# A change to a kernel

A Trainium2 kernel in raw Bass. Each change is traced through the code before it is run; then its result is given, and at the end why.

## The inputs

From the reference program:

~~~python
kernel_name = 'mk_adj_resnorm_d4_adj_128_6c685b'
~~~

The reference program's inputs, by name, type and shape:

~~~text
x: float32 [16, 1024, 128]
adj: float32 [16, 1024, 1024]
nodemask: int32 [16, 1024]
L0_gnn_U: float32 [128, 128]
L1_gnn_Wv: float32 [128, 128]
L1_gnn_bv: float32 [128]
L1_gnn_Wk: float32 [128, 128]
L1_gnn_bk: float32 [128]
L1_gnn_Wq: float32 [128, 128]
L1_gnn_bq: float32 [128]
L2_gnn_W: float32 [128, 128]
L2_gnn_a: float32 [4, 64]
L3_gnn_Wr1: float32 [128, 128]
L3_gnn_Wx1: float32 [128, 128]
L3_gnn_b1: float32 [128]
L3_gnn_g1: float32 [128]
L3_gnn_be1: float32 [128]
L3_gnn_Wr2: float32 [128, 128]
L3_gnn_Wx2: float32 [128, 128]
L3_gnn_b2: float32 [128]
L3_gnn_g2: float32 [128]
L3_gnn_be2: float32 [128]
L3_gnn_Wr3: float32 [128, 128]
L3_gnn_Wx3: float32 [128, 128]
L3_gnn_b3: float32 [128]
L3_gnn_g3: float32 [128]
L3_gnn_be3: float32 [128]
L3_gnn_Wl: float32 [384, 128]
L3_gnn_bl: float32 [128]
~~~

## The kernel

This version passes the check below. Parts that the changes do not touch are left out, as marked.

~~~python
from contextlib import ExitStack
import concourse.bass as bass
from concourse import mybir
G, N, D = 16, 1024, 128
P = 128
T = N // P
HALF = N // 2
HEADS = 4
DH = D // HEADS
EPS = 1e-5
BIG = 9.0e15
CLAMP = 9.0e13
SLOPE = 0.2
W32 = 32
CH = N // W32
# ... lines 16 to 29 stand in the diff
def counts(uses):
    return {kind: uses.count(kind) for kind in uses}
def earlier_use(uses, n, slots=SLOTS):
    if n >= slots:
        return n - slots, False
    return max(m for m in range(len(uses)) if m % slots == n % slots), True
def number(uses, n):
    return uses[:n].count(uses[n])
def layers_0_to_2(nc, S):
# ... lines 39 to 41 left out
    V, A, PE, GP = nc.vector, nc.scalar, nc.tensor, nc.gpsimd
    x, adj, mask_rows, U0, Wv, bv, Wk, bk, Wq, bq, W2, a2 = S.inputs_0_to_2
    dilated, x3_dram, h_dram = S.dilated, S.x3_dram, S.h_dram
    ident, ident16, row0, eps_t = S.ident, S.ident16, S.row0, S.eps_t
    ctx = ExitStack()
    with ctx:
        def sb(name, shape, dt):
            return ctx.enter_context(nc.sbuf_tensor(name, shape, dt))
        def sem(name):
            return ctx.enter_context(nc.semaphore(name))
# ... lines 52 to 54 left out
        u0 = sb("u0", [P, D], f32)
        wt = sb("wt", [P, 4, D], f32)
        wext = sb("wext", [P, D + 2 * HEADS], f32)
        ablk = sb("ablk", [P, 2 * HEADS], f32)
        wab = sb("wab", [P, HEADS, P], f32)
# ... lines 60 to 82 stand in the diff
        odn = sb("odn", [P, T], f32)
        cden = sb("cden", [P, T], f32)
        stats = sb("stats", [P, T, 6], f32)
        mv = sb("mv", [P, T, 2], f32)
        std = sb("std", [P, T], f32)
        shift = sb("shift", [P, T], f32)
# ... lines 89 to 93 left out
        comb = sb("comb", [P, 2, T, 33], f32)
# ... lines 95 to 97 left out
        bias = sb("bias", [P, QB, CH], f32)
# ... lines 99 to 110 left out
        num, even_up, big, first, last, after = (small[:, i, :] for i in range(6))
# ... lines 112 to 123 left out
        ps = ctx.enter_context(nc.psum_tensor("ps", [P, SLOTS, N], f32))
        s_const = sem("const_ready")
        s_turn = sem("gpsimd_waited")
        s_w = sem("weights_loaded")
        s_wt = sem("weights_transposed")
        s_wtc = sem("weights_copied")
        s_wa = sem("wa_in_psum")
        s_wac = sem("wa_copied")
# ... lines 132 to 138 stand in the diff
        s_std = sem("std_ready")
# ... lines 140 to 146 stand in the diff
        s_gmax = sem("src_max_everywhere")
        s_sc = sem("exponents_ready")
        s_ex = sem("exponentials_ready")
        s_va = sem("values_weighted")
        s_vb = sem("value_rest_ready")
        s_vh = sem("value_part_rounded")
# ... lines 153 to 157 left out
        s_hT = sem("x3t_stored")
        s_M = sem("dilation_loaded")
# ... lines 160 to 165 stand in the diff
        @block.sync
        def _(sp):
            for i, w in enumerate((Wv, Wk, Wq, W2)):
                sp.dma_start(wload[:, i, :], w).then_inc(s_w, 16)
            sp.dma_start(u0[:, :], U0).then_inc(s_w, 16)
# ... lines 171 to 173 left out
            sp.dma_start(bvrow[0:1, :], bv.rearrange("(o d) -> o d", o=1)).then_inc(s_w, 16)
            for h in range(HEADS):
# ... lines 176 to 197 stand in the diff
        def _(gp):
            GP.memset(bvrow[:, :], 0.0)
            GP.memset(ablk[:, :], 0.0)
# ... lines 201 to 207 left out
            gp.drain()
# ... lines 209 to 213 left out
            gp.drain()
            for q in range(4):
# ... lines 216 to 218 left out
                gp.drain()
# ... lines 220 to 222 left out
                gp.drain()
            GP.tensor_copy(ident16[:, :], ident[:, :])
            GP.tensor_scalar(bigI[:, :], ident[:, :], BIG, None, ALU.mult)
            gp.drain().then_inc(s_const, 1)
            def wait(semaphore, value):
                gp.wait_ge(semaphore, value)
                gp.sem_inc(s_turn, 1)
            def load_adj(b, par, first_one=False):
                if not first_one:
                    gp.wait_ge(s_used, (b - 1) * TILES2)
                gp.dma_start(adjb[par][:, :, :], adj[b].rearrange("(t p) c -> p t c", p=P)).then_inc(s_adj[par], 16)
            def load_dilation(half):
                for q in range(4):
                    for g in range(QB):
# ... lines 237 to 239 left out
                        gp.dma_start(mrow_i[32 * q:32 * q + 32, g, :], mask_rows[b]).then_inc(s_M, 16)
            def store_dilation(half):
                gp.wait_ge(s_dil, half + 1)
                for q in range(4):
                    for g in range(QB):
                        b = GROUP * half + QB * q + g
                        gp.dma_start(dilated[b].rearrange("(s r) c -> r s c", r=W32),
                                     M[32 * q:32 * q + 32, :, g, :]).then_inc(s_Mst, 16)
# ... lines 248 to 263 stand in the diff
                        GP.tensor_tensor(sgn[:, i, :], sgn[:, i, :], adjb[par][:, i, :], ALU.mult)
                        gp.drain().then_inc(s_ind, 1)
                if more:
                    load_adj(b + 2, par)
# ... lines 268 to 279 left out
        def _(pe):
            pe.wait_ge(s_const, 1)
            pe.wait_ge(s_w, 16 * 16)
            for i in range(4):
                PE.transpose(ps[:, 0, P * i:P * i + P], wload[:, i, :], ident[:, :])
            pe.drain().then_inc(s_wt, 1)
# ... lines 286 to 316 stand in the diff
                        o = slot()
                    r = 256 * (i % 4)
                    for j in range(T):
                        w = adjb[par][:, j, P * i:P * i + P]
                        PE.matmul(o[:, r:r + 129], w, y3[:, 0, j, :], start=(j == 0), stop=False)
                        PE.matmul(o[:, r:r + 128], w, y3[:, 1, j, 0:D], start=False, stop=False)
# ... lines 323 to 330 stand in the diff
                    for c in range(2):
                        ins = PE.matmul(o[:, HALF * c:HALF * c + HALF], wt[:, w, :], xT[:, HALF * c:HALF * c + HALF],
                                        start=True, stop=True)
                    ins.then_inc(full[kind], 1)
                o = slot()
                for t in range(T):
                    PE.matmul(o[:, P * t:P * t + P], xT[:, P * t:P * t + P], wt[:, 0, :], start=True, stop=False)
                    ins = PE.matmul(o[:, P * t:P * t + P], row0[:, :], bvrow[:, :], start=False, stop=True)
                ins.then_inc(full["v"], 1)
                pe.wait_ge(read["q"], nth(b, 1))
                pe.wait_ge(read["k"], nth(b, 1))
                def scores(i):
                    o = slot()
                    for c in range(2):
# ... lines 345 to 347 left out
                        ins = PE.matmul(o[:, cols], qT[:, P * i:P * i + P], kT[:, cols], start=False, stop=True)
                    ins.then_inc(full["s"], 1)
                scores(0)
                scores(1)
                for i in range(T):
                    o = slot()
                    pe.wait_ge(s_clamped, nth(b, T, i))
                    for j in range(T):
                        ins = PE.transpose(o[:, P * j:P * j + P], pN[:, i % 2, P * j:P * j + P], ident[:, :])
                    ins.then_inc(full["t"], 1)
# ... lines 358 to 361 left out
                    if i == 0:
                        pe.wait_ge(read["v"], nth(b, 1))
# ... lines 364 to 371 stand in the diff
                    if t == 0:
                        pe.wait_ge(read["x2t"], nth(b, 1))
                    r = 256 * (t % 4)
                    ins = PE.matmul(o[:, r:r + D + 2 * HEADS], xT[:, P * t:P * t + P], wext[:, :], start=True, stop=True)
                    if t % 4 == 3:
                        ins.then_inc(full["wh"], 1)
                def dst_scores(h):
                    o = slot()
                    for c in range(2):
                        ins = PE.matmul(o[:, HALF * c:HALF * c + HALF], wab[:, h, :], xT[:, HALF * c:HALF * c + HALF],
                                        start=True, stop=True)
                    ins.then_inc(full["sj"], 1)
                def head(h):
# ... lines 385 to 391 stand in the diff
                            pe.wait_ge(s_ind, nth(b, HEADS * TP, TP * h + i))
                        else:
                            pe.wait_ge(s_indv, nth(b, HEADS * (T - TP), (T - TP) * h + i - TP))
                        for j in range(T):
                            for s in range(3):
                                ins = PE.matmul(o[:, P * j:P * j + 66], sgn[:, i, P * j:P * j + P], vs[:, i, s, h, :],
# ... lines 398 to 430 stand in the diff
            A.copy(wt[:, :, :], ps[:, 0, 0:4 * P].rearrange("p (i d) -> p i d", i=4))
            A.copy(wext[:, 0:D], wload[:, 3, :])
            act.drain().then_inc(s_wtc, 1)
            act.wait_ge(s_wa, 1)
            A.copy(wext[:, D:D + 2 * HEADS], ps[:, 1, 0:2 * HEADS])
            act.drain()
# ... lines 437 to 473 stand in the diff
                    act.wait_ge(s_nmx, nth(b, T, i))
                    A.activation(pN[:, i % 2, :], ps[:, uses_of_s[i] % RING, :], ACT.Exp, bias=mx[:, 1, i:i + 1])\
                        .then_inc(read["s"], 1)
                exponentials(0)
                for i in range(T):
                    if i + 1 < T:
                        exponentials(i + 1)
# ... lines 481 to 525 stand in the diff
            V.memset(fl[:, :], 0.0)
# ... lines 527 to 556 left out
            def ranks(t):
                for g in range(QB):
                    V.tensor_tensor_scan(rank[:, g, :], M[:, t, g, :], M[:, t, g, :], 0.0, ALU.add, ALU.max)
                v.drain()
# ... lines 561 to 573 stand in the diff
                v.drain()
            def within_window(t):
# ... lines 576 to 608 left out
                    to_flag(e1[:, :, :])
# ... lines 610 to 615 stand in the diff
                def scan():
                    ranks(t)
                def remove():
                    removed(t)
                def check():
# ... lines 621 to 628 left out
                def update():
                    V.tensor_tensor(M32[:, t, :, :], M32[:, t, :, :], rm32[:, :, :], ALU.bitwise_xor)
                    v.drain()
                    for op in (0, 1):
                        for g in range(QB):
                            cols = M32[:, :, g, bass.ds(t * (W32 // 4), W32 // 4)]
                            hit = hit32[:, g, :].rearrange("p (s c) -> p s c", s=CH)
                            lost = rmT32[:, g, :].rearrange("p (s c) -> p s c", s=CH)
                            if op == 0:
                                V.tensor_tensor(hit, cols, lost, ALU.bitwise_and)
# ... lines 639 to 699 stand in the diff
                    V.scalar_tensor_tensor(xn[:, i, :], o[:, 0:D], cden[:, i:i + 1], xn[:, i, :], ALU.mult, ALU.add)\
# ... lines 701 to 703 left out
                for i in range(T):
                    if i + 2 < T:
                        row_max(i + 2)
# ... lines 707 to 718 stand in the diff
                V.tensor_tensor(sc[:, 2], wh[:, :, D + HEADS:D + 2 * HEADS], top, ALU.add)
# ... lines 720 to 725 left out
                whh = wh[:, :, 0:D].rearrange("p t (h c) -> p t h c", h=HEADS)
                for e in range(2):
                    V.tensor_tensor(va[:, :, :, 33 * e:33 * e + DH], whh, ex[:, e].unsqueeze(3).broadcast_to([P, T, HEADS, DH]),
# ... lines 729 to 734 stand in the diff
                        V.tensor_tensor(sgn[:, i, :], sgn[:, i, :], adjb[par][:, i, :], ALU.mult).then_inc(s_indv, 1)
# ... lines 736 to 745 stand in the diff
                    v.drain()
                    V.tensor_tensor(comb[:, 0], comb[:, 0], comb[:, 1], ALU.add)
# ... lines 748 to 750 left out
                    V.tensor_tensor(comb[:, 0, :, 0:DH], comb[:, 0, :, 0:DH],
# ... lines 752 to 764 stand in the diff
                v.drain()
# ... lines 766 to 776 stand in the diff
    ALU, ACT, AX = mybir.AluOpType, mybir.ActivationFunctionType, mybir.AxisListType
    V, A, PE, GP = nc.vector, nc.scalar, nc.tensor, nc.gpsimd
    mask_tiles, blocks, Wl, bl = S.inputs_3
    ident, ident16, row0, eps_t = S.ident, S.ident16, S.row0, S.eps_t
    L = len(blocks)
    ctx = ExitStack()
    with ctx:
        def sb(name, shape, dt):
            return ctx.enter_context(nc.sbuf_tensor(name, shape, dt))
        def sem(name):
            return ctx.enter_context(nc.semaphore(name))
# ... lines 788 to 801 left out
        rest = sb("rest3", [P, T, D], f32)
# ... lines 803 to 805 left out
        y3 = sb("y33", [P, 3, T, D + 1], bf16)
        rden = sb("rden3", [P, T], f32)
# ... lines 808 to 814 left out
        stats = sb("stats3", [P, T, 6], f32)
        mv = sb("mv3", [P, T, 2], f32)
        std = sb("std3", [P, T], f32)
        ps = ctx.enter_context(nc.psum_tensor("ps3", [P, SLOTS, N], f32))
        cn = counts(USES_SAGE)
        full = {k: sem(f"sage_{k}_in_psum") for k in cn}
        read = {k: sem(f"sage_{k}_read") for k in cn}
        s_w = sem("sage_weights_loaded")
        s_ad = [sem(f"dilated{i}_loaded") for i in range(2)]
        s_adt = [sem(f"adt{i}_loaded") for i in range(2)]
        s_adts = [sem(f"adt{i}_stored") for i in range(2)]
        s_hin = [sem(f"h{i}_loaded") for i in range(2)]
        s_hs = [sem(f"h{i}_stored") for i in range(2)]
        s_parts = sem("sage_y_parts_ready")
# ... lines 829 to 836 left out
        s_pin = [sem(f"final{i}_loaded") for i in range(2)]
        s_pp = sem("projection_in_psum")
        s_pr = sem("projection_read")
        s_var = sem("final_variance_ready")
        s_std = sem("final_std_ready")
        s_out = sem("out_ready")
        s_st = [sem(f"out{i}_stored") for i in range(2)]
        def nth(g, count, i=0):
            return g * count + (i + 1)
# ... lines 846 to 855 left out
        def _(sp):
# ... lines 857 to 867 left out
            for l in range(L):
                def graph(b, par, peeled):
                    g = b + l * G
                    if l > 0:
                        sp.wait_ge(full["agg"], (g - 1) * cn["agg"])
                        sp.dma_start(adt[par][:, :, :], S.adt_dram[b]).then_inc(s_adt[par], 16)
                    if l > 0 or not peeled:
                        sp.wait_ge(full["yz"], (g - 1) * cn["yz"])
                    sp.dma_start(hin[par][:, 0, :], S.h_dram[l, b]).then_inc(s_hin[par], 16)
                    if not peeled:
                        store(g - 2, b - 2, par)
                def store(g, b, par):
                    if l == 0:
                        sp.wait_ge(read["adt"], nth(g, cn["adt"], T - 1))
                        sp.dma_start(S.adt_dram[b], adt[par][:, :, :]).then_inc(s_adts[par], 16)
                    sp.wait_ge(read["rt"], nth(g, 1))
                    sp.dma_start(S.h_dram[l + 1, b], hout[par][:, :]).then_inc(s_hs[par], 16)
# ... lines 885 to 913 left out
            def graph(b, par, peeled):
                if not peeled:
                    gp.wait_ge(full["adt"], (b - 1) * cn["adt"])
                gp.dma_start(ad[par][:, :, :], S.dilated[b].rearrange("(t p) c -> p t c", p=P)).then_inc(s_ad[par], 16)
# ... lines 918 to 928 left out
                    def slot():
                        n = at[0]
                        at[0] += 1
                        m, before = earlier_use(uses, n)
                        kind = uses[m]
                        if not before:
                            pe.wait_ge(read[kind], nth(g, cn[kind], number(uses, m)))
                        elif not (isinstance(b, int) and b == 0):
                            pe.wait_ge(read[kind], nth(g - 1, cn[kind], number(uses, m)))
                        return ps[:, slot_of(n), :]
# ... lines 939 to 1003 left out
                def graph(b, par, peeled):
                    g = b + l * G
                    if l == 0:
                        if not peeled:
                            act.wait_ge(s_adts[par], even(b - 2, par))
                        for j in range(T):
                            act.wait_ge(full["adt"], nth(b, cn["adt"], j))
                            A.copy(adt[par][:, j, :], ps[:, j % SLOTS, :]).then_inc(read["adt"], 1)
                    act.wait_ge(s_ss, nth(g, 1))
                    A.activation(nrm[:, :], ss[:, :], ACT.Sqrt).then_inc(s_nrm, 1)
                    if l > 0 or not peeled:
                        act.wait_ge(s_hs[par], even(g - 2, par))
                    act.wait_ge(full["rt"], nth(g, 1))
                    o = ps[:, (len(uses) - 1) % SLOTS, :]
                    A.activation(hout[par][:, :], o, ACT.Copy, accum_out=sums[:, 0, bass.ds(b, 1)])
                    A.activation(junk[:, :], o, ACT.Square, accum_out=sums[:, 1, bass.ds(b, 1)])
                    act.drain().then_inc(read["rt"], 1)
# ... lines 1021 to 1141 left out
def build(nc, S):
    f32, bf16, u8 = mybir.dt.float32, mybir.dt.bfloat16, mybir.dt.uint8
    S.dilated = nc.dram_tensor("dilated", [G, N, N], u8, kind="Internal").ap()
    S.adt_dram = nc.dram_tensor("adt_dram", [G, P, T, N], bf16, kind="Internal").ap()
    S.x3_dram = nc.dram_tensor("x3_dram", [G, N, D], f32, kind="Internal").ap()
    S.h_dram = nc.dram_tensor("h_dram", [4, G, D, N], f32, kind="Internal").ap()
    with ExitStack() as ctx:
        S.ident = ctx.enter_context(nc.sbuf_tensor("ident", [P, P], f32))
        S.ident16 = ctx.enter_context(nc.sbuf_tensor("ident16", [P, P], bf16))
        S.row0 = ctx.enter_context(nc.sbuf_tensor("row0", [P, P], f32))
        S.eps_t = ctx.enter_context(nc.sbuf_tensor("eps_t", [P, 1], f32))
        S.zeroed = ctx.enter_context(nc.semaphore("bias_rows_zeroed"))
# ... lines 1154 to 1177 left out
    S = SimpleNamespace(out=out)
    S.inputs_0_to_2 = [ap[n] for n in ["x", "adj", "mask_rows"] + _NAMES[3:12]]
    S.inputs_3 = (ap["mask_tiles"], [[ap[f"L3_gnn_{w}{l}"] for w in ("Wr", "Wx", "b", "g", "be")] for l in (1, 2, 3)],
                  ap["L3_gnn_Wl"], ap["L3_gnn_bl"])
# ... lines 1182 to 1184 left out
~~~

## The check

Each version is built for the chip and then run in the instruction-level simulator with its race detector on. The run must end, and the outputs must be finite and agree with the reference within bounds. A version can fail by a data race, a semaphore race, a deadlock, NaN or inf, wrong values, a read of memory that it has not written, or a refusal by the build. The simulator fills memory that was never written with NaN and refuses most reads of bytes that still belong to an earlier tile.

## Change 1, to the kernel above

~~~diff
--- before.py
+++ after.py
@@ -16,14 +16,17 @@
 QB = 2
 GROUP = 4 * QB
 MAGIC = 8388608.0
-USES = ["xt", "y", "agg", "agg", "x1t", "q", "k", "v", "s", "s"]
+USES_FIRST = ["xt", "y", "agg", "agg"]
+_LAYER_1 = ["x1t", "q", "k", "v", "s", "s"]
 for _i in range(T):
-    USES += ["t"] + (["s"] if _i + 2 < T else []) + ["o"]
-USES += ["x2t", "wh", "wh", "sj", "qa", "qa", "qa", "qa", "sj", "sj", "sj", "x3t"]
+    _LAYER_1 += ["t"] + (["s"] if _i + 2 < T else []) + ["o"]
+USES_LAST = _LAYER_1 + ["x2t", "wh", "wh", "sj", "qa", "sj", "qa", "sj", "qa", "sj", "qa", "x3t"]
+USES = _LAYER_1 + ["x2t", "wh", "wh", "sj"] + USES_FIRST + ["qa", "sj", "qa", "sj", "qa", "sj", "qa", "x3t"]
 RING = 3
 HEAD_SLOT = 3
+FILL = (2, 2, 2, 1)
 TILES2 = HEADS * T
-TP = 5
+TP = 4
 USES_SAGE = ["adt"] * T + ["yz", "yz", "agg", "agg", "rt"]
 USES_SAGE_LATER = ["yz", "yz", "agg", "agg", "rt"]
 SLOTS = 4
@@ -60,23 +63,22 @@
         bqk = sb("bqk", [P, 2], f32)
         bvrow = sb("bvrow", [P, D], f32)
         adjb = [sb(f"adj{i}", [P, T, N], bf16) for i in range(2)]
-        x_in = sb("x_in", [P, T, D], f32)
-        xn = sb("xn", [P, T, D], f32)
-        xT = sb("xT", [P, N], f32)
+        xns = [sb(f"xn{i}", [P, T, D], f32) for i in range(2)]
+        xTs = [sb(f"xT{i}", [P, N], f32) for i in range(2)]
         pN = sb("pN", [P, 2, N], f32)
         wload = pN[:, 0, 0:4 * D].rearrange("p (i d) -> p i d", i=4)
-        pT_qa = sb("pT_qa", [P, 2 * T * HEADS * 33], f32)
+        pT_qa = sb("pT_qa", [P, HEADS * T * 66], f32)
         pT = pT_qa[:, 0:2 * N].rearrange("p (i j c) -> p i j c", i=2, j=T)
-        qa = pT_qa[:, :].rearrange("p (e t h c) -> p e t h c", e=2, t=T, h=HEADS)
+        qa = pT_qa[:, :].rearrange("p (h t c) -> p h t c", h=HEADS, t=T)
         qT = sb("qT", [P, N], f32)
         kT = sb("kT", [P, N], f32)
+        y3 = pN[:, :, :].rearrange("p i c -> p (i c)").bitcast(bf16)[:, 0:3 * T * (D + 1)]\
+            .rearrange("p (s t c) -> p s t c", s=3, t=T)
+        y_rest = kT[:, :].rearrange("p (t c) -> p t c", t=T)
+        agg = qT[:, :].rearrange("p (t c) -> p t c", t=T)
         vo = sb("vo", [P, T, D + 1], f32)
-        parts = sb("parts", [P, T * 3 * HEADS * 66], bf16)
-        vs = parts[:, :].rearrange("p (t s h c) -> p t s h c", t=T, s=3, h=HEADS)
-        y3 = parts[:, 0:3 * T * 129].rearrange("p (s t c) -> p s t c", s=3, t=T)
-        va_all = sb("va", [P, T * HEADS * 66], f32)
-        va = va_all[:, :].rearrange("p (t h c) -> p t h c", t=T, h=HEADS)
-        rest = va_all[:, 0:N].rearrange("p (t c) -> p t c", t=T)
+        vs = sb("vs", [P, T, 3, HEADS, 66], bf16)
+        va = sb("va", [P, T, HEADS, 66], f32)
         wh = sb("wh", [P, T, D + 2 * HEADS], f32)
         sgn = sb("sgn", [P, T, N], bf16)
         rden = sb("rden", [P, T], f32)
@@ -132,7 +134,7 @@
         full = {k: sem(f"{k}_in_psum") for k in counts(USES)}
         read = {k: sem(f"{k}_read") for k in counts(USES)}
         s_adj = [sem(f"adj{i}_loaded") for i in range(2)]
-        s_x = sem("x_loaded")
+        s_x = [sem(f"x{i}_loaded") for i in range(2)]
         s_parts = sem("y_parts_ready")
         s_aggd = sem("degrees_inverted")
         s_var = sem("variance_ready")
@@ -140,7 +142,6 @@
         s_shift = sem("shift_ready")
         s_xn = sem("xn_ready")
         s_xnst = sem("x3_stored")
-        s_xused = sem("x_added")
         s_nmx = sem("row_max_ready")
         s_clamped = sem("p_clamped")
         s_smax = sem("src_max_of_partitions")
@@ -160,6 +161,12 @@
         s_dil = sem("dilation_done")
         s_Mst = sem("dilation_stored")
         cn = counts(USES)
+        def done(b, kind, i=0):
+            return (b + (1 if kind in USES_FIRST else 0)) * cn[kind] + (i + 1)
+        def norm(b, layer, last):
+            return 3 * b + {1: 2, 0: 3, 2: 3 if last else 4}[layer]
+        def half_of(b, par):
+            return b * 8 + (16 - 8 * par)
         def nth(b, kind_count, i=0):
             return b * kind_count + (i + 1)
         block = ctx.enter_context(nc.Block())
@@ -176,22 +183,23 @@
                 for e in range(2):
                     sp.dma_start(ablk[DH * h:DH * h + DH, HEADS * e + h:HEADS * e + h + 1],
                                  a2[h, DH * e:DH * e + DH].rearrange("(d o) -> d o", o=1)).then_inc(s_w, 16)
-            def graph(b, first_one):
-                if not first_one:
-                    sp.wait_ge(s_xused, b)
-                sp.dma_start(x_in[:, :, :], x[b].rearrange("(t p) d -> p t d", p=P)).then_inc(s_x, 16)
-                if not first_one:
-                    store(b - 1)
-            def store(b):
-                sp.wait_ge(s_xn, nth(b, 3, 2))
-                sp.dma_start(x3_dram[b].rearrange("(t p) d -> p t d", p=P), xn[:, :, :]).then_inc(s_xnst, 16)
-                sp.wait_ge(read["x3t"], nth(b, 1))
-                sp.dma_start(h_dram[0, b], xT[:, :]).then_inc(s_hT, 16)
-            graph(0, True)
-            graph(1, False)
-            with sp.Fori(2, G) as b:
-                graph(b, False)
-            store(G - 1)
+            def load(b, par):
+                sp.dma_start(xns[par][:, :, :], x[b].rearrange("(t p) d -> p t d", p=P)).then_inc(s_x[par], 16)
+            def graph(b, par, last=False, more=True):
+                sp.wait_ge(s_xn, norm(b, 2, last))
+                sp.dma_start(x3_dram[b].rearrange("(t p) d -> p t d", p=P), xns[par][:, :, :]).then_inc(s_xnst, 16)
+                sp.wait_ge(read["x3t"], done(b, "x3t"))
+                sp.dma_start(h_dram[0, b], xTs[par][:, :]).then_inc(s_hT, 16)
+                if more:
+                    sp.wait_ge(s_xnst, nth(b, 16, 15))
+                    load(b + 2, par)
+            load(0, 0)
+            load(1, 1)
+            with sp.Fori(0, G // 2 - 1) as pair:
+                for par in range(2):
+                    graph(pair * 2 + par, par)
+            graph(G - 2, 0, more=False)
+            graph(G - 1, 1, last=True, more=False)
             sp.wait_ge(s_xnst, 16 * G)
             sp.wait_ge(s_hT, 16 * G)
         @block.gpsimd
@@ -248,16 +256,11 @@
                 gp.wait_ge(s_Mst, 16 * GROUP * (half + 1))
             def graph(b, par, more):
                 for i in range(T):
-                    wait(read["s"], nth(b, T, i))
+                    wait(read["s"], done(b, "s", i))
                     GP.tensor_scalar(pN[:, i % 2, :], pN[:, i % 2, :], 1.0, None, ALU.min)
                     gp.drain().then_inc(s_clamped, 1)
                 wait(s_smax, nth(b, 1))
                 GP.partition_all_reduce(gmax[:, :], smax[:, :], P, bass.bass_isa.ReduceOp.max).then_inc(s_gmax, 1)
-                for s in range(2):
-                    wait(s_va, nth(b, 1))
-                    wait(s_vh, nth(b, 3, s))
-                    GP.tensor_tensor(va[:, :, :, :], va[:, :, :, :], vs[:, :, s, :, :], ALU.subtract)
-                    gp.drain().then_inc(s_vb, 1)
                 for h in range(HEADS):
                     for i in range(TP):
                         wait(s_sgn, nth(b, TILES2, T * h + i))
@@ -286,31 +289,35 @@
             pe.wait_ge(s_wtc, 1)
             PE.matmul(ps[:, 1, 0:2 * HEADS], wt[:, 3, :], ablk[:, :], start=True, stop=True).then_inc(s_wa, 1)
             pe.wait_ge(s_wac, 1)
-            def graph(b, par, first_one):
+            def ring(b, uses, before):
                 at = [0]
                 def slot():
                     n = at[0]
                     at[0] += 1
-                    m, before = earlier_use(USES, n, RING)
-                    kind = USES[m]
-                    if before and not first_one:
-                        pe.wait_ge(read[kind], nth(b - 1, cn[kind], number(USES, m)))
-                    elif not before:
-                        pe.wait_ge(read[kind], nth(b, cn[kind], number(USES, m)))
+                    if n >= RING:
+                        pe.wait_ge(read[uses[n - RING]], done(b, uses[n - RING], number(uses, n - RING)))
+                    elif before == "layer 0 only":
+                        pe.wait_ge(read["agg"], 2)
+                    elif before:
+                        m = max(m for m in range(len(USES)) if m % RING == n)
+                        pe.wait_ge(read[USES[m]], done(b - 1, USES[m], number(USES, m)))
                     return ps[:, n % RING, :]
-                def transposes(kind, src):
-                    o = slot()
-                    for t in range(T):
-                        ins = PE.transpose(o[:, P * t:P * t + P], src[:, t, :], ident[:, :])
-                    ins.then_inc(full[kind], 1)
-                pe.wait_ge(s_x, 16 * (b + 1))
-                transposes("xt", x_in)
+                return slot
+            def transposes(slot, kind, src):
+                o = slot()
+                for t in range(T):
+                    ins = PE.transpose(o[:, P * t:P * t + P], src[:, t, :], ident[:, :])
+                ins.then_inc(full[kind], 1)
+            def x_times_u(b, par, slot):
+                pe.wait_ge(s_x[par], half_of(b, par))
+                transposes(slot, "xt", xns[par])
                 o = slot()
                 pe.wait_ge(read["xt"], nth(b, 1))
                 for t in range(T):
-                    ins = PE.matmul(o[:, P * t:P * t + P], xT[:, P * t:P * t + P], u0[:, :], start=True, stop=True)
+                    ins = PE.matmul(o[:, P * t:P * t + P], xTs[par][:, P * t:P * t + P], u0[:, :], start=True, stop=True)
                 ins.then_inc(full["y"], 1)
-                pe.wait_ge(s_adj[par], b * 8 + (16 - 8 * par))
+            def aggregate(b, par, slot):
+                pe.wait_ge(s_adj[par], half_of(b, par))
                 pe.wait_ge(s_parts, nth(b, 1))
                 for i in range(T):
                     if i % 4 == 0:
@@ -323,8 +330,12 @@
                         ins = PE.matmul(o[:, r:r + 128], w, y3[:, 2, j, 0:D], start=False, stop=(j == T - 1))
                     if i % 4 == 3:
                         ins.then_inc(full["agg"], 1)
-                pe.wait_ge(s_xn, nth(b, 3, 0))
-                transposes("x1t", xn)
+            def graph(b, par, before="a graph", last=False):
+                uses = USES_LAST if last else USES
+                slot = ring(b, uses, before)
+                xn, xT = xns[par], xTs[par]
+                pe.wait_ge(s_xn, 3 * b + 1)
+                transposes(slot, "x1t", xn)
                 for kind, w in (("q", 2), ("k", 1)):
                     o = slot()
                     pe.wait_ge(read["x1t"], nth(b, 1))
@@ -364,8 +375,8 @@
                     for j in range(T):
                         ins = PE.matmul(o[:, 0:D + 1], pT[:, i % 2, j, :], vo[:, j, :], start=(j == 0), stop=(j == T - 1))
                     ins.then_inc(full["o"], 1)
-                pe.wait_ge(s_xn, nth(b, 3, 1))
-                transposes("x2t", xn)
+                pe.wait_ge(s_xn, norm(b, 1, last))
+                transposes(slot, "x2t", xn)
                 for t in range(T):
                     if t % 4 == 0:
                         o = slot()
@@ -385,7 +396,7 @@
                     o = ps[:, HEAD_SLOT, :]
                     if h > 0:
                         pe.wait_ge(s_phr, nth(b, HEADS, h - 1))
-                    elif not first_one:
+                    elif before == "a graph":
                         pe.wait_ge(s_phr, b * HEADS)
                     for i in range(T):
                         if i < TP:
@@ -398,33 +409,37 @@
                                                 start=(i == 0 and s == 0 and j % 4 == 0),
                                                 stop=(i == T - 1 and s == 2 and j % 4 == 3))
                         ins.then_inc(s_used, 1)
-                dst_scores(0)
-                for e in range(2):
+                def neighbours(h):
+                    o = slot()
+                    if h == 0:
+                        pe.wait_ge(s_vh, nth(b, 3, 2))
                     for j in range(T):
-                        if j % 4 == 0:
-                            o = slot()
-                        if e == 0 and j == 0:
-                            pe.wait_ge(s_vh, nth(b, 3, 2))
-                        r = 256 * (j % 4)
                         for i in range(T):
                             for s in range(3):
-                                ins = PE.matmul(o[:, r:r + HEADS * 33].rearrange("p (h c) -> p h c", h=HEADS),
-                                                adjb[par][:, i, P * j:P * j + P], vs[:, i, s, :, 33 * e:33 * e + 33],
+                                ins = PE.matmul(o[:, P * j:P * j + 66], adjb[par][:, i, P * j:P * j + P], vs[:, i, s, h, :],
                                                 start=(i == 0 and s == 0), stop=(i == T - 1 and s == 2))
-                        if j % 4 == 3:
-                            ins.then_inc(full["qa"], 1)
-                for h in range(1, HEADS):
-                    dst_scores(h)
-                    head(h - 1)
-                head(HEADS - 1)
-                pe.wait_ge(s_xn, nth(b, 3, 2))
-                transposes("x3t", xn)
-                assert at[0] == len(USES)
-            graph(0, 0, True)
-            graph(1, 1, False)
-            with pe.Fori(1, G // 2) as pair:
+                    ins.then_inc(full["qa"], 1)
+                dst_scores(0)
+                if not last:
+                    x_times_u(b + 1, 1 - par, slot)
+                    aggregate(b + 1, 1 - par, slot)
+                for h in range(HEADS):
+                    neighbours(h)
+                    if h + 1 < HEADS:
+                        dst_scores(h + 1)
+                    head(h)
+                pe.wait_ge(s_xn, norm(b, 2, last))
+                transposes(slot, "x3t", xn)
+            slot_0 = ring(-1, USES_FIRST, None)
+            x_times_u(0, 0, slot_0)
+            aggregate(0, 0, slot_0)
+            graph(0, 0, before="layer 0 only")
+            graph(1, 1)
+            with pe.Fori(1, G // 2 - 1) as pair:
                 for par in range(2):
-                    graph(pair * 2 + par, par, False)
+                    graph(pair * 2 + par, par)
+            graph(G - 2, 0)
+            graph(G - 1, 1, last=True)
         @block.scalar
         def _(act):
             act.wait_ge(s_wt, 1)
@@ -437,37 +452,42 @@
             for h in range(HEADS):
                 A.copy(wab[:, h, :], wext[:, D + HEADS + h:D + HEADS + h + 1].broadcast_to([P, P]))
             act.drain().then_inc(s_wac, 1)
-            def graph(b):
+            def ring(b, uses):
                 at = [0]
                 def slot(kind):
-                    n = USES.index(kind, at[0])
+                    n = uses.index(kind, at[0])
                     at[0] = n + 1
-                    act.wait_ge(full[kind], nth(b, cn[kind], number(USES, n)))
+                    act.wait_ge(full[kind], done(b, kind, number(uses, n)))
                     return ps[:, n % RING, :]
-                def layernorm(which):
-                    act.wait_ge(s_var, nth(b, 3, which))
-                    A.activation(std[:, :], mv[:, :, 1], ACT.Sqrt, bias=eps_t[:, 0:1]).then_inc(s_std, 1)
-                    act.wait_ge(s_shift, nth(b, 3, which))
-                    for t in range(T):
-                        A.activation(xn[:, t, :], xn[:, t, :], ACT.Identity, bias=shift[:, t:t + 1], scale=rden[:, t:t + 1])
-                    act.drain().then_inc(s_xn, 1)
-                if not (isinstance(b, int) and b == 0):
-                    act.wait_ge(s_hT, b * 16)
-                A.copy(xT[:, :], slot("xt")).then_inc(read["xt"], 1)
-                if not (isinstance(b, int) and b == 0):
-                    act.wait_ge(s_xnst, b * 16)
+                return slot
+            def deviation(count):
+                act.wait_ge(s_var, count)
+                A.activation(std[:, :], mv[:, :, 1], ACT.Sqrt, bias=eps_t[:, 0:1]).then_inc(s_std, 1)
+            def normalise(count, xn):
+                act.wait_ge(s_shift, count)
+                for t in range(T):
+                    A.activation(xn[:, t, :], xn[:, t, :], ACT.Identity, bias=shift[:, t:t + 1], scale=rden[:, t:t + 1])
+                act.drain().then_inc(s_xn, 1)
+            def copy_xt(b, par, slot):
+                if not isinstance(b, int) or b > 1:
+                    act.wait_ge(s_hT, (b - 1) * 16)
+                A.copy(xTs[par][:, :], slot("xt")).then_inc(read["xt"], 1)
+            def relu_agg(b, slot):
                 for c in range(2):
                     a = slot("agg").rearrange("p (t d) -> p t d", t=4)
                     act.wait_ge(s_aggd, nth(b, 2, c))
                     for t in range(4):
-                        A.activation(xn[:, 4 * c + t, :], a[:, t, 0:D], ACT.Relu, scale=odn[:, 4 * c + t:4 * c + t + 1])
+                        A.activation(agg[:, 4 * c + t, :], a[:, t, 0:D], ACT.Relu, scale=odn[:, 4 * c + t:4 * c + t + 1])
                     act.drain().then_inc(read["agg"], 1)
-                layernorm(0)
+            def graph(b, par, first_one=False, last=False):
+                uses = USES_LAST if last else USES
+                slot = ring(b, uses)
+                xn, xT = xns[par], xTs[par]
                 A.copy(xT[:, :], slot("x1t")).then_inc(read["x1t"], 1)
                 A.activation(qT[:, :], slot("q"), ACT.Relu, bias=bqk[:, 0:1]).then_inc(read["q"], 1)
                 A.activation(kT[:, :], slot("k"), ACT.Relu, bias=bqk[:, 1:2]).then_inc(read["k"], 1)
                 A.activation(vo[:, :, 0:D], slot("v").rearrange("p (t d) -> p t d", t=T), ACT.Relu).then_inc(read["v"], 1)
-                uses_of_s = [n for n, kind in enumerate(USES) if kind == "s"]
+                uses_of_s = [n for n, kind in enumerate(uses) if kind == "s"]
                 def exponentials(i):
                     if i >= 2:
                         act.wait_ge(full["t"], nth(b, T, i - 2))
@@ -481,45 +501,64 @@
                     if i >= 2:
                         act.wait_ge(full["o"], nth(b, T, i - 2))
                     A.copy(pT[:, i % 2, :, :], slot("t").rearrange("p (j i) -> p j i", j=T)).then_inc(read["t"], 1)
-                layernorm(1)
+                deviation(norm(b, 1, last))
+                normalise(norm(b, 1, last), xn)
                 A.copy(xT[:, :], slot("x2t")).then_inc(read["x2t"], 1)
                 for c in range(2):
                     A.copy(wh[:, 4 * c:4 * c + 4, :],
                            slot("wh").rearrange("p (t d) -> p t d", t=4)[:, :, 0:D + 2 * HEADS]).then_inc(read["wh"], 1)
-                def signs(h):
-                    o = slot("sj")
-                    for i in range(T):
+                act.drain()
+                def signs(h, o, tiles):
+                    for i in tiles:
                         if h > 0:
                             act.wait_ge(s_used, nth(b, TILES2, T * (h - 1) + i))
-                        elif not (isinstance(b, int) and b == 0):
+                        elif not first_one:
                             act.wait_ge(s_used, b * TILES2)
                         A.activation(sgn[:, i, :], o, ACT.Sign, bias=wh[:, i, D + h:D + h + 1]).then_inc(s_sgn, 1)
-                    act.drain().then_inc(read["sj"], 1)
-                act.drain()
-                signs(0)
+                    if T - 1 in tiles:
+                        act.drain().then_inc(read["sj"], 1)
+                o = slot("sj")
+                if not last:
+                    copy_xt(b + 1, 1 - par, slot)
+                signs(0, o, range(T // 2))
                 act.wait_ge(s_sc, nth(b, 1))
                 A.activation(ex[:, 0], sc[:, 0], ACT.Exp)
                 A.activation(ex[:, 1], sc[:, 0], ACT.Exp, scale=SLOPE)
                 A.activation(ex[:, 2], sc[:, 1], ACT.Exp, scale=1.0 - SLOPE)
                 A.activation(ex[:, 3], sc[:, 2], ACT.Exp, scale=SLOPE - 1.0)
                 act.drain().then_inc(s_ex, 1)
+                signs(0, o, range(T // 2, T))
                 for s in range(3):
                     if s == 0:
                         act.wait_ge(s_va, nth(b, 1))
                     else:
                         act.wait_ge(s_vb, nth(b, 2, s - 1))
                     A.copy(vs[:, :, s, :, :], va[:, :, :, :]).then_inc(s_vh, 1)
-                for e in range(2):
-                    for c in range(2):
-                        A.copy(qa[:, e, 4 * c:4 * c + 4, :, :].rearrange("p t h c -> p t (h c)"),
-                               slot("qa").rearrange("p (t d) -> p t d", t=4)[:, :, 0:HEADS * 33]).then_inc(read["qa"], 1)
-                for h in range(1, HEADS):
-                    signs(h)
-                layernorm(2)
+                if not last:
+                    relu_agg(b + 1, slot)
+                for h in range(HEADS):
+                    A.copy(qa[:, h, :, :], slot("qa").rearrange("p (t d) -> p t d", t=T)[:, :, 0:66]).then_inc(read["qa"], 1)
+                    if h + 1 < HEADS:
+                        signs(h + 1, slot("sj"), range(T))
+                    if h == 1 and not last:
+                        deviation(norm(b, 0, last))
+                    if h == 2 and not last:
+                        normalise(norm(b, 0, last), xns[1 - par])
+                deviation(norm(b, 2, last))
+                normalise(norm(b, 2, last), xn)
                 A.copy(xT[:, :], slot("x3t")).then_inc(read["x3t"], 1)
-            graph(0)
-            with act.Fori(1, G) as b:
-                graph(b)
+            slot_0 = ring(-1, USES_FIRST)
+            copy_xt(0, 0, slot_0)
+            relu_agg(0, slot_0)
+            deviation(1)
+            normalise(1, xns[0])
+            graph(0, 0, first_one=True)
+            graph(1, 1)
+            with act.Fori(1, G // 2 - 1) as pair:
+                for par in range(2):
+                    graph(pair * 2 + par, par)
+            graph(G - 2, 0)
+            graph(G - 1, 1, last=True)
         @block.vector
         def _(v):
             V.memset(keepz[:, :, :], 1.0)
@@ -561,13 +600,14 @@
                 V.tensor_tensor(num, rank[:, :, N - 1], bias[:, :, bass.ds(t, 1)].rearrange("p g o -> p (g o)"), ALU.add)
                 v.drain()
                 thresholds()
-            def removed(t):
+            def rank_flags():
                 for g in range(QB):
                     V.tensor_scalar(rm[:, g, :], rank[:, g, :], small[:, 3, g:g + 1], None, ALU.is_equal)
                 v.drain()
                 for g in range(QB):
                     V.scalar_tensor_tensor(rm[:, g, :], rank[:, g, :], small[:, 4, g:g + 1], rm[:, g, :], ALU.is_ge, ALU.max)
                 v.drain()
+            def removed(t):
                 V.tensor_tensor(rm8, rm[:, :, :], M[:, t, :, :], ALU.mult)
                 v.drain()
                 V.transpose(rmT.rearrange("p g c -> p (g c)"), rm8.rearrange("p g c -> p (g c)"))
@@ -610,6 +650,7 @@
                 V.tensor_copy(M[:, t, :, win], dwin[:, :, 1:W32 + 1])
                 v.drain()
                 ranks(t)
+                rank_flags()
                 removed(t)
             def dilation_pieces(t):
                 win = bass.ds(t * W32, W32)
@@ -639,61 +680,63 @@
                             else:
                                 V.tensor_tensor(cols, cols, hit, ALU.bitwise_xor)
                         v.drain()
-                return [scan, remove, check, update]
-            def graph(b, par, t0):
+                return [scan, rank_flags, remove, check, update]
+            def ring(b, uses):
                 at = [0]
+                def slot(kind):
+                    n = uses.index(kind, at[0])
+                    at[0] = n + 1
+                    v.wait_ge(full[kind], done(b, kind, number(uses, n)))
+                    return ps[:, n % RING, :]
+                return slot
+            def moments(xn):
+                v.drain()
+                for t in range(T):
+                    V.bn_stats(stats[:, t, :], xn[:, t, :])
+                v.drain()
+                for t in range(T):
+                    V.bn_aggr(mv[:, t, :], stats[:, t, :])
+                v.drain().then_inc(s_var, 1)
+            def scale_and_shift(count):
+                v.wait_ge(s_std, count)
+                V.reciprocal(rden[:, :], std[:, :])
+                v.drain()
+                V.scalar_tensor_tensor(shift[:, :], mv[:, :, 0], -1.0, rden[:, :], ALU.mult, ALU.mult)
+                v.drain().then_inc(s_shift, 1)
+            def y_parts(slot):
+                y = slot("y").rearrange("p (t d) -> p t d", t=T)
+                V.memset(y3[:, 0, :, D:D + 1], 1.0)
+                V.tensor_copy(y3[:, 0, :, 0:D], y)
+                v.drain()
+                V.tensor_tensor(y_rest, y, y3[:, 0, :, 0:D], ALU.subtract).then_inc(read["y"], 1)
+                v.drain()
+                V.tensor_copy(y3[:, 1, :, 0:D], y_rest)
+                v.drain()
+                V.tensor_tensor(y_rest, y_rest, y3[:, 1, :, 0:D], ALU.subtract)
+                v.drain()
+                V.tensor_copy(y3[:, 2, :, 0:D], y_rest).then_inc(s_parts, 1)
+            def degrees(slot, c):
+                a = slot("agg").rearrange("p (t d) -> p t d", t=4)
+                V.reciprocal(odn[:, 4 * c:4 * c + 4], a[:, :, D]).then_inc(s_aggd, 1)
+            def add_aggregate(b, xn):
+                v.wait_ge(read["agg"], nth(b, 2, 1))
+                V.tensor_tensor(xn[:, :, :], xn[:, :, :], agg, ALU.add)
+            def graph(b, par, t0, last=False):
                 pieces = [p for s in range(4) for p in dilation_pieces(t0 + s)]
+                uses = USES_LAST if last else USES
+                slot = ring(b, uses)
+                xn = xns[par]
                 def fill(n):
                     for _ in range(n):
                         pieces.pop(0)()
-                def slot(kind):
-                    n = USES.index(kind, at[0])
-                    at[0] = n + 1
-                    v.wait_ge(full[kind], nth(b, cn[kind], number(USES, n)))
-                    return ps[:, n % RING, :]
-                def layernorm(which):
-                    v.drain()
-                    for t in range(T):
-                        V.bn_stats(stats[:, t, :], xn[:, t, :])
-                    v.drain()
-                    for t in range(T):
-                        V.bn_aggr(mv[:, t, :], stats[:, t, :])
-                    v.drain().then_inc(s_var, 1)
-                    v.wait_ge(s_std, nth(b, 3, which))
-                    V.reciprocal(rden[:, :], std[:, :])
-                    v.drain()
-                    V.scalar_tensor_tensor(shift[:, :], mv[:, :, 0], -1.0, rden[:, :], ALU.mult, ALU.mult)
-                    v.drain().then_inc(s_shift, 1)
-                V.memset(y3[:, 0, :, D:D + 1], 1.0)
-                V.memset(vo[:, :, D:D + 1], 1.0)
-                fill(1)
-                y = slot("y").rearrange("p (t d) -> p t d", t=T)
-                V.tensor_copy(y3[:, 0, :, 0:D], y)
-                v.drain()
-                V.tensor_tensor(rest, y, y3[:, 0, :, 0:D], ALU.subtract).then_inc(read["y"], 1)
-                v.drain()
-                V.tensor_copy(y3[:, 1, :, 0:D], rest)
-                v.drain()
-                V.tensor_tensor(rest, rest, y3[:, 1, :, 0:D], ALU.subtract)
-                v.drain()
-                V.tensor_copy(y3[:, 2, :, 0:D], rest).then_inc(s_parts, 1)
-                fill(1)
-                for c in range(2):
-                    a = slot("agg").rearrange("p (t d) -> p t d", t=4)
-                    V.reciprocal(odn[:, 4 * c:4 * c + 4], a[:, :, D]).then_inc(s_aggd, 1)
-                    if c == 0:
-                        fill(1)
-                v.wait_ge(read["agg"], nth(b, 2, 1))
-                V.tensor_tensor(xn[:, :, :], xn[:, :, :], x_in[:, :, :], ALU.add).then_inc(s_xused, 1)
-                layernorm(0)
-                fill(1)
+                fill(2)
                 def row_max(i):
                     V.reduce_max(mx[:, 0, i:i + 1], slot("s"), AX.X)
                     v.drain()
                     V.tensor_scalar(mx[:, 1, i:i + 1], mx[:, 0, i:i + 1], CLAMP, -1.0, ALU.min, ALU.mult).then_inc(s_nmx, 1)
-                uses_of_o = [n for n, kind in enumerate(USES) if kind == "o"]
+                uses_of_o = [n for n, kind in enumerate(uses) if kind == "o"]
                 def add_attended(i):
-                    v.wait_ge(full["o"], nth(b, T, i))
+                    v.wait_ge(full["o"], done(b, "o", i))
                     o = ps[:, uses_of_o[i] % RING, :]
                     V.reciprocal(cden[:, i:i + 1], o[:, D:D + 1])
                     v.drain()
@@ -707,12 +750,15 @@
                     if i in (1, 3, 5, 7):
                         fill(1)
                     add_attended(i)
-                layernorm(1)
+                moments(xn)
+                fill(1)
+                scale_and_shift(norm(b, 1, last))
                 fill(1)
                 v.wait_ge(read["wh"], nth(b, cn["wh"], 1))
                 V.tensor_reduce(smax[:, :], wh[:, :, D:D + HEADS].rearrange("p t h -> p h t"), AX.X, ALU.max)
                 v.drain().then_inc(s_smax, 1)
-                fill(1)
+                if not last:
+                    y_parts(slot)
                 v.wait_ge(s_gmax, nth(b, 1))
                 top = gmax[:, :].unsqueeze(1).broadcast_to([P, T, HEADS])
                 V.tensor_tensor(sc[:, 0], wh[:, :, D:D + HEADS], top, ALU.subtract)
@@ -729,6 +775,10 @@
                                     ALU.mult)
                     V.tensor_copy(va[:, :, :, 33 * e + DH], ex[:, e])
                 v.drain().then_inc(s_va, 1)
+                for s in range(2):
+                    v.wait_ge(s_vh, nth(b, 3, s))
+                    V.tensor_tensor(va[:, :, :, :], va[:, :, :, :], vs[:, :, s, :, :], ALU.subtract)
+                    v.drain().then_inc(s_vb, 1)
                 def mask(h):
                     for i in range(TP, T):
                         v.wait_ge(s_sgn, nth(b, TILES2, T * h + i))
@@ -736,10 +786,9 @@
                 def combine(h):
                     v.wait_ge(s_used, nth(b, TILES2, T * h + T - 1))
                     o = ps[:, HEAD_SLOT, :].rearrange("p (t d) -> p t d", t=T)
-                    if h == 0:
-                        v.wait_ge(read["qa"], nth(b, cn["qa"], cn["qa"] - 1))
-                    V.tensor_tensor(comb[:, 1], qa[:, 1, :, h, :], o[:, :, 33:66], ALU.subtract)
-                    V.tensor_tensor(comb[:, 0], qa[:, 0, :, h, :], o[:, :, 0:33], ALU.add)
+                    v.wait_ge(read["qa"], done(b, "qa", h))
+                    V.tensor_tensor(comb[:, 1], qa[:, h, :, 33:66], o[:, :, 33:66], ALU.subtract)
+                    V.tensor_tensor(comb[:, 0], qa[:, h, :, 0:33], o[:, :, 0:33], ALU.add)
                     v.drain().then_inc(s_phr, 1)
                     V.tensor_tensor(comb[:, 0], comb[:, 0], ex[:, 2, :, h].unsqueeze(2).broadcast_to([P, T, 33]), ALU.mult)
                     V.tensor_tensor(comb[:, 1], comb[:, 1], ex[:, 3, :, h].unsqueeze(2).broadcast_to([P, T, 33]), ALU.mult)
@@ -752,13 +801,22 @@
                                     cden[:, :].unsqueeze(2).broadcast_to([P, T, DH]), ALU.mult)
                     v.drain()
                     V.tensor_tensor(xn[:, :, DH * h:DH * h + DH], xn[:, :, DH * h:DH * h + DH], comb[:, 0, :, 0:DH], ALU.add)
-                fill(1)
+                if not last:
+                    for c in range(2):
+                        degrees(slot, c)
                 for h in range(HEADS):
                     mask(h)
-                    fill((2, 1, 1, 1)[h])
+                    if h == 1 and not last:
+                        add_aggregate(b + 1, xns[1 - par])
+                        moments(xns[1 - par])
+                    fill(FILL[h])
                     combine(h)
-                assert not pieces
-                layernorm(2)
+                    if h == 1 and not last:
+                        scale_and_shift(norm(b, 0, last))
+                v.drain()
+                moments(xn)
+                fill(len(pieces))
+                scale_and_shift(norm(b, 2, last))
             for half in range(2):
                 v.wait_ge(s_M, 32 * GROUP * (half + 1))
                 V.tensor_scalar(bias[:, :, :], mrow_i[:, :, :], 0.0, -1.0e5, ALU.is_equal, ALU.mult)
@@ -766,11 +824,20 @@
                 V.tensor_scalar(bias[:, :, :], bias[:, :, :], 0.5, None, ALU.add)
                 v.drain()
                 if half == 0:
-                    for par in range(2):
-                        graph(par, par, 4 * par)
-                with v.Fori(1 - half, G // 4) as pair:
+                    V.memset(vo[:, :, D:D + 1], 1.0)
+                    slot_0 = ring(-1, USES_FIRST)
+                    y_parts(slot_0)
+                    for c in range(2):
+                        degrees(slot_0, c)
+                    add_aggregate(0, xns[0])
+                    moments(xns[0])
+                    scale_and_shift(1)
+                with v.Fori(0, G // 4 - half) as pair:
                     for par in range(2):
                         graph(pair * 2 + (GROUP * half + par), par, pair * 8 + 4 * par)
+                if half == 1:
+                    graph(G - 2, 0, CH - 8)
+                    graph(G - 1, 1, CH - 4, last=True)
                 v.drain().then_inc(s_dil, 1)
 def layer_3(nc, S):
     f32, bf16, u8, i32 = mybir.dt.float32, mybir.dt.bfloat16, mybir.dt.uint8, mybir.dt.int32
~~~

### Trace

**Step 1. Hunks in order.**
- Constants: use lists split into `USES_FIRST`, `_LAYER_1`, `USES`, `USES_LAST`; `FILL` is new; `TP` goes 5 to 4.
- Buffers: `xns`/`xTs` doubled, `x_in` gone; `y3` now views `pN`, `y_rest` views `kT`, `agg` views `qT`; `vs` and `va` own their bytes; `qa` is head-major.
- Semaphores: `s_x` becomes a pair, `s_xused` goes; helpers `done`, `norm`, `half_of` arrive.
- SP: loads into `xns[par]`, stores from `xns`/`xTs`.
- GpSimd: the `va` subtraction leaves.
- PE: layer 0 of graph b+1 moves inside graph b; `neighbours(h)` replaces the old loop over halves.
- ACT: the same move, split `signs`, layernorm split in two.
- DVE: `rank_flags` is a separate piece, layer 0 moves, `va` subtraction arrives, last graph is peeled.

**Step 2. Ring positions.** `_LAYER_1` holds 6 + 8 + 6 + 8 = 28 uses. In `USES`: x2t 28, wh 29 and 30, sj 31, xt 32, y 33, agg 34 and 35, qa 36, sj 37, qa 38, sj 39, qa 40, sj 41, qa 42, x3t 43. PE issues `dst_scores(0)`, `x_times_u`, `aggregate`, then neighbours/dst_scores/head in turn, then x3t: the same order. ACT and DVE find slots with `uses.index(kind, at[0])`, in ascending order. For the next graph, slots 0, 1, 2 were last qa (42), x3t (43), sj (41), and `max(m ... m % RING == n)` picks those. `USES_LAST` has 40 uses and nothing follows it. The prologue uses slots 0, 1, 2, 0, and graph 0 waits `read["agg"]` at 2, which follows `s_aggd` and, through `s_parts`, the read of y. Slots agree on all engines.

**Step 3. Counts.** `done` gives layer-0 kinds (b+1)·cn + i+1: in the prologue, b = -1, xt is 1 and agg 1, 2; in graph 0, xt is 2. `norm`: L0(0)=1, L1(0)=2, L0(1)=3, L2(0)=4, L1(1)=5. PE waits `3 * b + 1` before x1t, which is L2(b-1) and so also L0(b). Last graph: 47 and 48; DVE's total is 1 + 15·3 + 2 = 48. `half_of`: b=0 gives 16, b=1 par 1 gives 16, b=2 gives 32, b=15 gives 128. All agree.

**Step 4. Does PE's earlier layer 0 close a cycle?** PE's first agg (34) needs `read["sj"]` of use 31, so ACT must end `signs(0)`. ACT's second half waits `s_sc`; DVE sends it after `y_parts`, which waits `full["y"]`; PE sends that after `read["xt"]`, which ACT gives in `copy_xt`, ahead of `signs(0)`. The chain ends. Then `s_va`, `s_vh`, `s_vb` alternate between DVE and ACT with no PE wait; DVE reaches `degrees`, PE has sent agg, ACT runs `relu_agg`. Use 35 needs read xt, use 36 needs read y: both given.

**Step 5. The head loop.** Use 37 waits agg 0, 38 waits agg 1, 39 waits qa 0, 40 waits sj 1, 41 waits qa 1, 42 waits sj 2, 43 waits qa 2. `signs(1)` needs head 0's `s_used`, issued before `neighbours(1)`. At h=1 DVE does mask(1), moments, combine(1), then waits `s_std`; ACT's deviation comes after `signs(2)`, which needs head(1) and sj 2. Head(1) needs mask(1), already done, and sj 2 needs qa 0. Head(2) needs combine(1), which is ahead of DVE's wait. At h=2 ACT normalises after `signs(3)`, which needs head(2), hence mask(2), which DVE reaches once `s_std` came. No cycle found.

**Step 6. `y3` over `pN`.** 3·8·129 bf16 take 6192 of 8192 bytes. Does DVE write while PE still transposes `pN`? `slot("y")` comes before the memset, and the Trainium skill states matmuls complete in program order, so `full["y"]` follows every transpose, each of which waited `s_clamped`. In the prologue `wload` lies there: PE's y follows `s_wac`, after ACT's drained copy of `wload[:, 3, :]`. The other direction: ACT writes `pN` in graph b+1 after `full["agg"]` for both halves. Unwritten column D of parts 1 and 2 is never read, since `y3[:, 1, j, 0:D]` stops short.

**Step 7. `kT` and `qT` views.** Scores end before `full["y"]`, so `y_rest` may overwrite `kT`; DVE's last read is ahead of `s_parts`, thus of agg, which ACT awaited before writing `kT`. ACT writes `agg` after that too. DVE reads it after `read["agg"]` at 2(b+1)+2; `qT` is rewritten after ACT waited `s_shift`, which follows the add.

**Step 8. `xns` and `xTs`.** `load(b + 2, par)` follows `read["x3t"]` and `s_xnst` at 16(b+1), with one store in flight. `copy_xt(b+1)` waits 16·b on `s_hT`: graphs 0 to b-1, and store b cannot be issued before ACT's own x3t copy later in graph b, so the count is met only by full landings. For b+1 = 1 the buffer is fresh.

**Step 9. `std`, `rden`, `shift`, `mv` shared by two interleaved norms.** L0(b+1) is normalised and drained before ACT's L2 deviation; DVE overwrites `rden` only after that `s_std`. DVE's L2 moments overwrite `mv` after it awaited L0's `s_std`. No overlap remains.

**Step 10. `vs`, `va`, `qa`, `vo`.** DVE subtracts after `s_vh` at 3b+1+s, ACT's next copy waits `s_vb`. GpSimd's removed waits went with its removed increments. All 66 columns of `va` are written. `qa` lies over `pT`; ACT writes it after `full["qa"]`, past the o matmuls, and writes `pT` again after L2's `s_var`, past combine(3). The single `vo` memset is followed by drains before `s_parts`. `neighbours` runs one column group at a time in a bank, so a later `start=True` clears bits of finished groups only, as the Trainium skill's PSUM page allows.

**Step 11. Pieces.** 5·4 = 20; fills are 2 + 4 + 2 + 7 = 15, then `fill(len(pieces))` runs 5. Steps t: 0 to 31 in the first half; 0 to 23 in the loop, then 24 and 28. `rm` now survives between pieces; whether it aliases graph scratch stands in left-out lines, as `rank` already did cross pieces.

**Step 12. Space and DVE hazards.** Growth is one `xT`, 4096 bytes; the total cannot be formed. `moments` opens with a drain after each update of `xn`, and y's steps are drained.

**Step 13. Weighing.** No fault was followed to a failure. The riskiest new access is DVE's write of `y3` into `pN`, closed by `v.wait_ge(full[kind], done(b, kind, ...))` inside `slot("y")`, and on the way back by ACT's wait for `full["agg"]`. What stays open is SBUF room and unseen aliases. The forecast is a pass.

Verdict before the run: it passes the check (chance of passing: 77 in 100).

### Result

The version passed the check.

## Why change 1 passed

A near version failed with a data race:

~~~text
RaceCondition: Single-core race (core 0)
WRITE(pN) without proper synchronization with prior op READ(pN) which is PE instruction #1, but this WRITE is only synchronized with PE instructions through #0.
Prior Instruction I-1114 :  PE Matmult wait:S[weights_loaded]>=256 out=[dt.float32@ps_set:[[4096, 128], [1, 128]]] in=[dt.float32@ident_set:[[128, 128], [1, 128]], dt.float32@pN_set:[[2048, 128], [1, 128]]] start_tensor_calc=True stop_tensor_calc=True is_transpose=True tile_size=(128, 128) tile_position=(0, 0) 
Current Instruction I-15306 : DVE Memset out=[dt.bfloat16@pN_set+128:[[4096, 128], [129, 8]]] mode=Const constant=16256 
~~~

From that version to this one:

~~~diff
--- before.py
+++ after.py
@@ -705,6 +705,6 @@
                 v.drain().then_inc(s_shift, 1)
             def y_parts(slot):
+                y = slot("y").rearrange("p (t d) -> p t d", t=T)
                 V.memset(y3[:, 0, :, D:D + 1], 1.0)
-                y = slot("y").rearrange("p (t d) -> p t d", t=T)
                 V.tensor_copy(y3[:, 0, :, 0:D], y)
                 v.drain()
~~~

The change lays `y3` over `pN`, a buffer that PE also reads: as `wload` in the weight transposes of the prologue, and as the attention probabilities in `PE.transpose(o[:, P * j:P * j + P], pN[:, i % 2, ...` in each graph. DVE's first write into it is `V.memset(y3[:, 0, :, D:D + 1], 1.0)` in `y_parts`.

What keeps it right is that `y = slot("y")` stands before that memset, since `slot` issues `v.wait_ge(full[kind], ...)`. PE increments `full["y"]` on a matmul issued after those transposes, and the PSUM skill page states that matmuls start and complete in program order.

The near version has the two lines the other way round. Its message names a DVE Memset writing `pN_set+128` with pattern `[129, 8]`, which is column D of part 0, against a PE transpose that waits `weights_loaded` and reads `pN`. The write is "only synchronized with PE instructions through #0", so no wait on DVE covered PE instruction #1. The swap alone separates the two versions. The message shows the prologue pair. In the loop the order is not what protects `pN`: before `y_parts`, `add_attended` has already made DVE wait for `full["o"]` of every tile, which PE gives after the transposes that read `pN`. That follows from the code and was not singled out by a run.

On a chip. No chip run of this version is shown, and a pass in the simulator leaves that open.

The trace in hindsight. The forecast was right. Step 6 decided it: it named "`slot("y")` comes before the memset" and the `wload` overlap, the very pair in the near version's message. In Step 8, "one store in flight" holds for the stores counted on `s_xnst`; the `h_dram` store may be in flight beside it, but it counts on `s_hT`. The counts recomputed in steps 2, 3, 6 and 11 hold: 28 and 44 uses, 48 norms, 6192 of 8192, 20 pieces. The pass settles the space left open in step 12 and, for the simulator, the aliases behind left-out lines in step 11.

To carry over. When a buffer is laid over one that another engine reads, find the first write through the new name, even a small memset of constants, and check that a wait covering that reader's last read stands before it on the writing engine.
